# A change to a kernel

A Trainium2 kernel in raw Bass. Each change is traced through the code before it is run; then its result is given, and at the end why.

## The inputs

From the reference program:

~~~python
kernel_name = 'mk_seq_preln_d2_jaxref_r8_10c911'
~~~

The reference program's inputs, by name, type and shape:

~~~text
L0_attn_x: float32 [16, 512, 128]
L0_attn_Wq: float32 [128, 128]
L0_attn_Wk: float32 [128, 128]
L0_attn_Wv: float32 [128, 128]
L0_ffn_w_gate: int32 [384, 128]
L0_ffn_w_up: int32 [384, 128]
L0_ffn_w_down: int32 [128, 384]
L1_attn_mask: int32 [2, 256]
L1_attn_Wq: float32 [128, 128]
L1_attn_Wk: float32 [128, 128]
L1_attn_Wv: float32 [128, 128]
L1_attn_gq: float32 [8]
L1_attn_bq: float32 [8]
L1_attn_gk: float32 [8]
L1_attn_bk: float32 [8]
L1_attn_Wo: float32 [128, 128]
L1_attn_bo: float32 [128]
L1_ffn_norm_w: float32 [128]
L1_ffn_router_w: float32 [128, 8]
L1_ffn_w1: float32 [8, 128, 256]
L1_ffn_w3: float32 [8, 128, 256]
L1_ffn_w2: float32 [8, 256, 128]
~~~

## The kernel

This version passes the check below. Parts that the changes do not touch are left out, as marked.

~~~python
from contextlib import ExitStack
import concourse.bass as bass
from concourse import mybir
F32 = mybir.dt.float32
BF16 = mybir.dt.bfloat16
I32 = mybir.dt.int32
U32 = mybir.dt.uint32
ALU = mybir.AluOpType
ACT = mybir.ActivationFunctionType
X_AXIS = mybir.AxisListType.X
P = 128
BATCHES, SEQ, DIM = 16, 512, 128
TILES = SEQ // P
HEADS, HD = 16, 8
QUADS = HEADS // 4
STEPS = BATCHES * QUADS
HIDDEN = 384
EXPERTS, FF, LOOPS = 8, 256, 2
NEG = -1e30
RSQRT_SEED = float(0x5F3759DF)
ONE_TWICE = 1.0019378662109375
def due(count):
    return not isinstance(count, int) or count > 0
def at_most(count, total):
    return min(count, total) if isinstance(count, int) else count
def within(v, end):
    return not isinstance(v, int) or 0 <= v < end
class Chain:
    def __init__(self, eng, sem, start):
        self.eng, self.sem, self.start, self.n = eng, sem, start, 0
    def link(self, ins):
        self.n += 1
        ins.then_inc(self.sem, 1)
        self.eng.wait_ge(self.sem, self.start + self.n)
SEED_LINKS, CUBIC_LINKS, NEWTON_LINKS = 1, 4, 2
RSQRT_LINKS = SEED_LINKS + CUBIC_LINKS + NEWTON_LINKS
CUBIC = 0.375
def rsqrt_seed(c, y, v):
    c.link(c.eng.tensor_scalar(y.bitcast(I32), v.bitcast(I32), -0.5, RSQRT_SEED, ALU.mult, ALU.add))
def cubic_root(c, y, v, t):
    c.link(c.eng.tensor_tensor(t, y, y, ALU.mult))
    c.link(c.eng.tensor_tensor(t, v, t, ALU.mult))
def cubic_step(c, y, t):
    c.link(c.eng.scalar_tensor_tensor(t, t, -10.0 / 3.0, t, ALU.add, ALU.mult))
    c.link(c.eng.scalar_tensor_tensor(y, t, 5.0, y, ALU.add, ALU.mult))
def newton(c, y, v, t):
    e = c.eng
    c.link(e.tensor_tensor(t, y, y, ALU.mult))
    c.link(e.scalar_tensor_tensor(t, v, -0.5 * CUBIC ** 3, t, ALU.mult, ALU.mult))
    return e.scalar_tensor_tensor(y, t, 1.5 * CUBIC, y, ALU.add, ALU.mult)
def rsqrt(c, y, v, t):
    rsqrt_seed(c, y, v)
    cubic_root(c, y, v, t)
    cubic_step(c, y, t)
    return newton(c, y, v, t)
def tile_of(t, i):
    return t[:, bass.ds(i, 1), :].rearrange("p a d -> p (a d)")
class Norm:
    GROUP, PARTS, LINKS = 4, 12, 12
    def __init__(self, sb, sem, x, l0_added):
        n = self.GROUP * TILES
        self.x, self.l0_added = x, l0_added
        self.stats = sb("stats", [P, n, 6], F32)
        self.mean, self.rstd = sb("mean", [P, 2, n], F32), sb("rstd", [P, 2, n], F32)
        self.diff, self.m2, self.var, self.tmp = (sb(k, [P, n], F32) for k in ("diff", "m2", "var", "rtmp"))
        self.chain = sem("ln_chain")
    def part(self, e, g, s):
# ... lines 68 to 83 left out
        if s == 5:
            e.wait_ge(self.chain, base + 2)
            e.tensor_scalar(mean, mean, 0.5, None, ALU.mult)
            e.tensor_scalar(m2, m2, 1.0 / DIM, 1e-5, ALU.mult, ALU.add)
            e.scalar_tensor_tensor(diff, diff, 0.25, diff, ALU.mult, ALU.mult).then_inc(self.chain, 1)
# ... lines 89 to 106 left out
    def apply(self, e, dst, b):
        g, at = b // self.GROUP, TILES * (b % self.GROUP)
        for i in range(TILES):
            last = e.tensor_scalar(dst[:, i, :], tile_of(self.x, TILES * b + i), self.mean[:, g % 2, at + i:at + i + 1],
                                   self.rstd[:, g % 2, at + i:at + i + 1], ALU.subtract, ALU.mult)
        return last
CENTER_LINKS = 5 + RSQRT_LINKS
def centers(dve, chain, center, tiles, start=0):
# ... lines 115 to 120 left out
    c.link(dve.tensor_tensor(diff, even, odd, ALU.subtract))
    dve.tensor_scalar(nmean, nmean, -0.5, None, ALU.mult)
    dve.tensor_scalar(var, var, 1.0 / DIM, None, ALU.mult)
    c.link(dve.scalar_tensor_tensor(diff, diff, 0.25, diff, ALU.mult, ALU.mult))
    c.link(dve.tensor_tensor(var, var, diff, ALU.add))
    c.link(dve.tensor_scalar(var, var, 1e-5, None, ALU.add))
    c.link(rsqrt(c, rstd, var, diff))
    assert c.n == CENTER_LINKS
CHUNK, CHUNKS, EARLY_CHUNKS = 8, 8, 3
def load_chunk(sp, x, x_dram, x_in, k):
    own = slice(CHUNK * k, CHUNK * k + CHUNK)
    sp.dma_start(x[:, own, :], x_dram[:, own, :]).then_inc(x_in[k], 16)
def setup(nc, x, w, sides, ints, tri, kept, center, packed, heads, x_in, x_dram):
    L0 = 3
    n_mats = len(sides)
    with ExitStack() as ctx:
        raw = ctx.enter_context(nc.sbuf_tensor("raw", [P, n_mats, P], F32))
        rawi = ctx.enter_context(nc.sbuf_tensor("rawi", [P, 3 * len(ints), P], I32))
        rawf = ctx.enter_context(nc.sbuf_tensor("rawf", [P, 3 * len(ints), P], F32))
        ps = ctx.enter_context(nc.psum_tensor("ps_setup", [P, 2 + len(ints), 512], F32))
        def sem(name):
            return ctx.enter_context(nc.semaphore(name))
# ... lines 143 to 147 left out
        def _(sp):
            load_chunk(sp, x, x_dram, x_in, 0)
            for k, (_, src) in enumerate(sides):
                sp.dma_start(raw[:, k, :], src).then_inc(first_in if k < L0 else second_in, 16)
            for k in range(1, EARLY_CHUNKS):
                load_chunk(sp, x, x_dram, x_in, k)
# ... lines 154 to 218 left out
        def _(act):
            for k, (_, srcs) in enumerate(ints):
                for c in range(3):
                    act.dma_start(rawi[:, 3 * k + c, :], srcs[c]).then_inc(ints_in, 16)
            act.wait_ge(turned, 1)
            for k in range(L0):
                placed(lambda to, of: act.activation(to, of, ACT.Copy), k)
            for m, (dst, _) in enumerate(ints):
                act.wait_ge(turned, 3 + m)
                act.activation(dst, ps[:, 2 + m, 0:3 * P].rearrange("p (c d) -> p c d", c=3), ACT.Copy)
        @block.vector
        def _(dve):
# ... lines 231 to 242 left out
            dve.wait_ge(ints_in, 16 * 3 * len(ints))
            dve.tensor_scalar(rawf[:, :, :], rawi[:, :, :], 1.0 / 127.0, None, ALU.mult).then_inc(scaled, 1)
            dve.wait_ge(turned, 2)
            for k in range(L0, n_mats):
                placed(dve.tensor_copy, k)
class Opening:
    def __init__(self, sb, sem, x, x_dram, x_in, small, small_in, kept, center, deep):
        self.x, self.x_dram, self.x_in = x, x_dram, x_in
        self.small, self.small_in = small, small_in
        self.kept, self.center, self.deep = kept, center, deep
        self.wsum = sb("wsum", [P, len(deep), 2, 8], F32)
        self.rows_set, self.centered, self.stats_made = sem("rows_set"), sem("centered"), sem("stats_made")
        self.center_chain, self.deep_chain = sem("center_chain"), sem("deep_chain")
    def loads(self, sp):
        for k in range(EARLY_CHUNKS, CHUNKS):
            load_chunk(sp, self.x, self.x_dram, self.x_in, k)
        for dst, src in self.small:
            sp.dma_start(dst, src).then_inc(self.small_in, 16)
    def fills(self, dve):
# ... lines 262 to 276 left out
        c.link(last)
        c.link(dve.tensor_scalar(self.wsum[:, :, :, :], self.wsum[:, :, :, :], -1.0 / HD, None, ALU.mult))
        for k, m in enumerate(self.deep):
            each = m.rearrange("p (g e c) -> p g c e", e=HD, c=8)
            dve.tensor_tensor(each, each, self.wsum[:, k, :, :].unsqueeze(3).to_broadcast([P, 2, 8, HD]), ALU.add)
class Stage:
    def __init__(self, sync, tensor, scalar, vector, gpsimd, **signals):
        self.sync, self.tensor, self.scalar, self.vector, self.gpsimd = sync, tensor, scalar, vector, gpsimd
        self.signals = signals
def attention(nc, ctx, tag, ps, shared, x, w, kept, center, causal, after=None, opening=None):
    scale = 1.0 if causal else float(DIM) ** -0.5
    lead, split_lead = 2, 1 if causal else 2
    if True:
        def sb(name, shape, dt):
            return ctx.enter_context(nc.sbuf_tensor(tag + name, shape, dt))
        def sem(name):
            return ctx.enter_context(nc.semaphore(tag + name))
# ... lines 294 to 303 left out
        SLOTS = len(slots1)
        slot_at = {-(-16 * k // SLOTS): k for k in range(SLOTS)}
        QT, KT, vv, nought = kept["QT"], kept["KT"], kept["vv"], kept["nought"]
        xn, xnT, turnedT, rest, slots = (shared[k] for k in ("xn", "xnT", "turnedT", "rest", "slots"))
        OT, nmax, nrest, mrows, rec, ao = (shared[k] for k in ("OT", "nmax", "nrest", "mrows", "rec", "ao"))
        spread = nc.dram_tensor(tag + "spread", (2, 2, 2, 6, P // 2, SEQ), BF16, kind="Internal").ap()
        PT = shared["PT"][:, 0:2 * 4 * sum(widths)].rearrange("p (m n) -> p m n", m=2)
# ... lines 311 to 329 left out
        if causal:
# ... lines 331 to 334 left out
            masked = sem("masked")
        late = opening(sb, sem) if opening else None
        HEAD_LINKS = 2 + RSQRT_LINKS
        M_LINKS, SPLIT_LINKS = 3, 3
        def width(i):
            return P * (i + 1) if causal else SEQ
        def first(i):
            return P * i if causal else 0
        def ring(bank, m, k):
            return bank[(SLOTS * m + k) % len(bank)]
        def freed(bank, m, k):
            return SLOTS * m + k + 1 - len(bank)
        def weights_of(m, i, heads):
            at, n = 4 * sum(widths[:i]) + widths[i] * (2 * (heads[0] % 2) + heads[0] // 2), widths[i] * len(heads)
            return PT[:, m % 2, at:at + n]
        def misc(r, use):
            return ps[:, M[use % len(M)], :]
        def turned_max(r):
            return misc(r, 1).bitcast(BF16)[:, 0:P]
        def read_of(g, r, use):
            n, b, qd = 8 * g + r, 2 * g + r // 4, r % 4
            none = None, 0, False
            if use == 1:
                return mt_used, n, within(n - 1, STEPS)
# ... lines 359 to 371 left out
        def read_before(g, r, use):
            for k in range(4 * r + use - len(M), 4 * r + use - 33, -len(M)):
                sem_, count, live = read_of(g, k // 4, k % 4)
                if live:
                    return sem_, count
            return None, 0
        def sync(sp, steps):
            def step(g, r):
# ... lines 380 to 407 left out
        def tensor(pe, steps, us=range(16)):
            def step(g, r):
# ... lines 410 to 463 left out
                def misc_free(use):
                    sem_, count = read_before(g, r, use)
                    if due(count):
                        pe.wait_ge(sem_, count)
                    elif after:
                        pe.wait_ge(after.fin_chain, 2 * 2 * BATCHES)
                def max_rows():
                    misc_free(1)
                    pe.wait_ge(m_ready, n)
                    pe.transpose(turned_max(r), mcols[:, :], w["identb"][:, :])\
                      .then_inc(mt_made, 1)
                def turned(use, src):
                    for t in range(TILES):
                        mm = pe.transpose(misc(r, use)[:, t * P:(t + 1) * P], src(t), w["ident"][:, :])
                    return mm
                def projected(use, src, weights):
                    for t in range(TILES):
                        mm = pe.matmul(misc(r, use)[:, t * P:(t + 1) * P], src[:, t * P:(t + 1) * P], weights[:, :],
                                       start=True, stop=True)
                    return mm
                def query_key(use, a):
                    misc_free(use)
                    src, weights = xnT[:, (par + lead) % 2, :], w["wk" if a else "wq"]
                    if causal:
                        projected(use, src, weights).then_inc(qp_made, 1)
                    else:
                        pe.matmul(misc(r, use), weights[:, :], src, start=True, stop=True).then_inc(qp_made, 1)
                def passing(use):
# ... lines 492 to 496 left out
                    if qd == 0 and use == 3 and within(b + lead, BATCHES):
                        misc_free(use)
                        pe.wait_ge(xn_ready, b + lead + 1)
                        turned(use, lambda t: xn[:, t, :]).then_inc(xt_made, 1)
                    if qd == 1 and use in (0, 2) and within(b + lead, BATCHES):
                        if use == 0:
# ... lines 503 to 600 left out
                def variance(a):
                    return dve.tensor_reduce(gvar[:, 64 * a:64 * a + 64].rearrange("p (g c) -> p g c", c=8),
                                             squares[:, a, :].rearrange("p (g e c) -> p g c e", e=HD, c=8), X_AXIS, ALU.add)
# ... lines 604 to 673 left out
        def gpsimd(pool, steps):
            def step(g, r):
                n, b, qd = 8 * g + r, 2 * g + r // 4, r % 4
                par = (r // 4) % 2
                def placed(a, at, src):
                    to = slots[:, a, at, :]
                    return pool.tensor_copy(to, src[:, a, :].unsqueeze(1).to_broadcast([P, to.shape[1], SEQ]))
# ... lines 681 to 690 left out
                if qd == 0 and within(b + lead, BATCHES):
# ... lines 692 to 700 left out
                    mean, rstd = (center[k][:, bass.ds(4 * (b + lead), TILES)].unsqueeze(2).to_broadcast([P, TILES, DIM])
                                  for k in ("nmean", "rstd"))
                    c.link(pool.tensor_tensor(xn[:, :, :], x[:, bass.ds(4 * (b + lead), TILES), :], mean, ALU.add))
                    pool.tensor_tensor(xn[:, :, :], xn[:, :, :], rstd, ALU.mult).then_inc(xn_ready, 1)
                def split(a):
                    k = b + split_lead
# ... lines 707 to 749 left out
    def __init__(self, attn, ffn):
        self.fin_chain, self.parts_ready, self.written = attn["fin_chain"], attn["parts_ready"], attn["written"]
        self.xt_made = attn["xt_made"]
        self.centered, self.center_groups, self.x_added = ffn["centered"], ffn["center_groups"], ffn["x_added"]
        self.h_ready, self.chunks = ffn["h_ready"], BATCHES * HIDDEN // P
def swiglu_int(nc, ctx, ps, shared, x, w, center, before):
    CH = HIDDEN // P
    T, G, U, D = 0, (1, 3), (2, 4), (5, 6)
    CENTER_GROUPS = (0, 2, 14)
    def sb(name, shape, dt):
        return ctx.enter_context(nc.sbuf_tensor("ffn_" + name, shape, dt))
    def sem(name):
        return ctx.enter_context(nc.semaphore("ffn_" + name))
    norm = Norm(sb, sem, x, before["x_added"])
    xn, xnT, sg = sb("xn", [P, TILES, DIM], F32), sb("xnT", [P, 2, SEQ], F32), sb("sg", [P, 2, SEQ], F32)
    hT = shared["PT"][:, 0:2 * CH * SEQ].rearrange("p (r c t) -> p r c t", r=2, c=CH)
    xn_ready, t_made, t_used = sem("xn_ready"), sem("t_made"), sem("t_used")
# ... lines 767 to 769 left out
    def tensor(pe, b, c):
        r = b % 2
        if within(b, BATCHES):
# ... lines 773 to 775 left out
            if m == 1:
                pe.wait_ge(before["exp_done"], STEPS * 16)
            if due(m - 1):
                pe.wait_ge(h_ready, m - 1)
# ... lines 780 to 782 left out
        if c == 0 and within(b - 1, BATCHES):
            pe.wait_ge(h_ready, CH * b)
            if b == 1:
                pe.wait_ge(before["ot_ready"], 2 * BATCHES)
            if due(b - 1):
                pe.wait_ge(x_added, b - 1)
# ... lines 789 to 793 left out
        if c == 1 and within(b + 1, BATCHES):
            pe.wait_ge(xn_ready, b + 2)
            if b == -1:
                pe.wait_ge(before["s1_used"], STEPS * 16)
            if due(b + 1):
                pe.wait_ge(t_used, b + 1)
            for t in range(TILES):
                mm = pe.transpose(ps[:, T, t * P:(t + 1) * P], xn[:, t, :], w["ident"][:, :])
            mm.then_inc(t_made, 1)
    def scalar(act, b, c):
# ... lines 804 to 815 left out
    def normed(dve, b):
        if due(b):
            dve.wait_ge(t_made, b)
        norm.apply(dve, xn, b).then_inc(xn_ready, 1)
    def vector(dve, b, c):
        r = b % 2
# ... lines 822 to 835 left out
        if c == 2 and within(b - 1, BATCHES):
# ... lines 837 to 841 left out
            if b in CENTER_GROUPS[1:] + (BATCHES,):
# ... lines 843 to 845 left out
                dve.sem_inc(centered, 1)
    return Stage(None, tensor, scalar, vector, None, norm=norm, x_added=x_added, centered=centered, h_ready=h_ready,
                 center_groups=CENTER_GROUPS)
def middle(nc, x, w, sides0, sides1, kept, center, rows_in, opening):
    with ExitStack() as ctx:
        def sb(name, shape, dt):
            return ctx.enter_context(nc.sbuf_tensor("mid_" + name, shape, dt))
        def sem(name):
            return ctx.enter_context(nc.semaphore("mid_" + name))
        ps = ctx.enter_context(nc.psum_tensor("mid_ps", [P, 8, 512], F32))
        blank = sb("blank", [P, 512], F32)
        blanked, zeroed = sem("blanked"), sem("zeroed")
        shared = {k: sb(k, *v) for k, v in {
            "xn": ([P, TILES, DIM], F32), "xnT": ([P, 2, SEQ], F32), "turnedT": ([P, 2, SEQ], F32), "rest": ([P, 2, SEQ], F32),
            "slots": ([P, 2, 6, SEQ], BF16), "OT": ([P, SEQ], F32), "nmax": ([P, 2, 2, 2 * TILES], F32),
            "nrest": ([P, 2, 2 * TILES], F32), "mrows": ([P, 2, P], BF16), "rec": ([P, TILES * 4, 2], F32),
# ... lines 862 to 874 left out
        after = After(one, ffn.signals)
        second = attention(nc, ctx, "l1_", ps, shared, x, sides1, kept, center, causal=True, after=after)
        late = one["late"]
        LEAD_IN, ENTER = 8, 4
        block = ctx.enter_context(nc.Block())
        def lead_in(eng, program, b, c):
            k = 3 * (b - ENTER) + c
            if 0 <= k < 4 * LEAD_IN:
                program(eng, (k // 4 - LEAD_IN,), range(4 * (k % 4), 4 * (k % 4) + 4))
# ... lines 884 to 948 left out
                    g, s = (b + 5) // 4, 3 * ((b + 5) % 4) + c
                    if g < BATCHES // Norm.GROUP:
                        ffn.signals["norm"].part(dve, g, s)
            second.vector(dve, (0,), range(4))
            for c in (1, 2):
                ffn.vector(dve, BATCHES, c)
            second.vector(dve, (0,), range(4, 16))
            second.vector(dve, range(1, STEPS + 8))
        @block.gpsimd
        def _(pool):
            first.gpsimd(pool, (-8,))
            pool.memset(blank[:, :], 0.0).then_inc(blanked, 1)
            first.gpsimd(pool, range(-7, STEPS + 4))
            second.gpsimd(pool, range(-8, STEPS + 8))
def experts(nc, x, z, w, tri, ins, out, rows_in):
    IT = 8
    GROUPS = BATCHES * TILES // IT
    CHUNKS = 4
    SIDES = (LOOPS + 1) * GROUPS
    RING, HELD = 8, 8
    TURN, MULT, LAG = 6, 2, 8
    BANKS = 3
    STAGES = 20
    sizes = [1] + [2] * (GROUPS - 1) + [1]
    UNITS = len(sizes)
    first_of = [sum(sizes[:u]) for u in range(UNITS)]
    tiles_in = [2 * IT * n + EXPERTS - 1 for n in sizes]
    base_of = [sum(tiles_in[:u]) for u in range(UNITS + 1)]
    N = base_of[UNITS]
    PACK = 8
    words_in = [-(-n // PACK) for n in tiles_in]
    word_of = [sum(words_in[:u]) for u in range(UNITS + 1)]
    HT, MOST = IT * max(sizes), max(tiles_in)
    CAP = IT * max(sizes) * P
    unit_of = [max(u for u in range(UNITS) if first_of[u] <= k) for k in range(LOOPS * GROUPS)]
    EARLY = 2
    begin = {2: 0, 3: 14, 4: 29, 5: 47, 6: 63, 7: 78, 8: 95, 9: 115, 10: 135, 11: 157, 12: 179, 13: 201, 14: 223, 15: 246,
             16: 270, 17: 283, 18: 292, 19: 314, 20: 325}
    transfers = ("s0 s1 s2 s3 g8 s4 s5 g9 s6 g10 s7 g11 s8 g12 s9 g13 s10 g14 s11 s12 g15 s13 g16 s14 g17 g18 s15 "
                 "g19 g20 g21 g22 g23").split()
    def length(k):
        return 14 if k < GROUPS else 20 if k < LOOPS * GROUPS else 8
    def sides(n):
        return [(k, s) for k, at in begin.items() for s in range(STAGES) if at + s * length(k) // STAGES == n]
    def routes(k):
        return k < LOOPS * GROUPS
    def gathers(k):
        return k >= GROUPS
    def unit_at(n):
        return max(u for u in range(UNITS) if base_of[u] <= n)
    def stored_by(u, s):
        return 16 * sum(1 for n in range(base_of[u + 1]) if n % RING == s)
    with ExitStack() as ctx:
        def sb(name, shape, dt):
            return ctx.enter_context(nc.sbuf_tensor("moe_" + name, shape, dt))
        def sem(name):
            return ctx.enter_context(nc.semaphore("moe_" + name))
        rows_out = [nc.dram_tensor(f"rows_out{u}", [tiles_in[u] * P, DIM], F32, kind="Internal").ap() for u in range(UNITS)]
        ps = ctx.enter_context(nc.psum_tensor("moe_ps", [P, 8, 512], F32))
        GU, XHY, T, R = (0, 1, 2), (3, 4, 5), 6, 7
        X, H, Y = 0, P, P + FF
        psR = ps[:, R, 0:IT * EXPERTS].rearrange("p (t e) -> p t e", e=EXPERTS)
        psK = ps[:, R, IT * EXPERTS:(2 * IT + 1) * EXPERTS].rearrange("p (t e) -> p t e", e=EXPERTS)
        w13 = sb("w13", [P, EXPERTS, 2 * FF], F32)
        w2 = sb("w2", [P, EXPERTS, FF // P, DIM], F32)
        xin = sb("xin", [P, RING, DIM], F32)
        xinT = sb("xinT", [P, 2, P], F32)
        sg = sb("sg", [P, BANKS, FF], F32)
        h = sb("h", [P, 4, FF], F32)
        hT = sb("hT", [P, 2, FF], F32)
        y = sb("y", [P, RING, DIM], F32)
        words = sb("words", [1, word_of[UNITS]], I32)
        places = sb("places", [1, max(words_in), PACK], F32)
# ... lines 1022 to 1024 left out
        row_of = sb("row_of", [1, N], I32)
        keep_sel = sb("keep_sel", [P, GROUPS, 2, IT, EXPERTS], F32)
        keep_at = sb("keep_at", [P, GROUPS, 2, IT], F32)
        keep_w = sb("keep_w", [P, LOOPS, 2, GROUPS * IT], F32)
        scat_idx = sb("scat_idx", [P, LOOPS, 2, GROUPS * IT], I32)
        gat_idx = sb("gat_idx", [P, LOOPS, 2, GROUPS * IT], I32)
        stats = sb("stats", [P, IT, 6], F32)
        mean, diff, m2, var, rstd, tmp, ms = (
            sb(name, [P, IT], F32) for name in ("mean", "diff", "m2", "var", "rstd", "rtmp", "ms"))
        yg = sb("yg", [P, 3, 2, IT, DIM], F32)
        xn = sb("xn", [P, 3, IT, DIM], F32)
        zT = sb("zT", [P, IT * P], F32)
        lg, sh, sh2, pr, key, at = (
            sb(name, [P, IT, EXPERTS], F32) for name in ("lg", "sh", "sh2", "pr", "key", "at"))
        mx, tot, both, best = (sb(name, [P, IT], F32) for name in ("mx", "tot", "both", "best"))
        second = sb("second", [P, IT], F32)
        e2 = sb("e2", [P, IT], F32)
        selb = sb("selb", [P, IT + 1, EXPERTS], BF16)
        prod = sb("prod", [P, 2, IT, EXPERTS], F32)
        val = sb("val", [P, 2, IT], F32)
        cum = sb("cum", [P, IT + 1, EXPERTS], F32)
        run_sum = sb("run_sum", [P, EXPERTS], F32)
        region = sb("region", [P, EXPERTS], F32)
        iota_i = sb("iota_i", [P, MOST], I32)
        iota_f = sb("iota_f", [P, MOST], F32)
        reg_i = sb("reg_i", [P, EXPERTS], I32)
        fall_i = sb("fall_i", [P, EXPERTS], I32)
        full = sb("full", [P, EXPERTS, HT], F32)
        ntiles = sb("ntiles", [P, EXPERTS], F32)
        base = sb("base", [P, EXPERTS], F32)
        last_t = sb("last_t", [P, EXPERTS], F32)
        pair = sb("pair", [P, EXPERTS, EXPERTS], F32)
        passed = sb("passed", [1, MOST, EXPERTS], F32)
        shares = sb("shares", [1, MOST, EXPERTS], F32)
        tab = sb("tab", [1, 4, MOST], F32)
        move = sb("move", [P, EXPERTS], F32)
        moved = sb("moved", [P, 2 * IT, EXPERTS], F32)
        moved_by = sb("moved_by", [P, 2 * IT], F32)
        falling = sb("falling", [P, EXPERTS], F32)
        upper = sb("upper", [P, P], BF16)
        ones = sb("ones", [P, P], BF16)
        const, w_in = sem("const"), sem("w_in")
        x_loaded = [sem(f"x_loaded{s}") for s in range(RING)]
        y_stored = [sem(f"y_stored{s}") for s in range(RING)]
        step_done, x_copied = sem("step_done"), sem("x_copied")
        sg_ready, h_ready = sem("sg_ready"), sem("h_ready")
        h_copied, y_ready = sem("h_copied"), sem("y_ready")
        gathered = [sem(f"gathered{a}") for a in range(3)]
        scattered = [sem(f"scattered{a}") for a in range(3)]
        added, xn_ready, z_ready = sem("added"), sem("xn_ready"), sem("z_ready")
        t_made, t_used = sem("t_made"), sem("t_used")
        r_made = sem("r_made")
        shifted, second_ready = sem("shifted"), sem("second_ready")
        exp_ready, e2_ready = sem("exp_ready"), sem("e2_ready")
        sel_ready, k_made = sem("sel_ready"), sem("k_made")
        scat_ready, tables = sem("scat_ready"), sem("tables")
        x_done, out_done = sem("x_done"), sem("out_done")
        side_chain = sem("side_chain")
        def tiles_of(k):
            return IT * (k % GROUPS)
        def run(tile, side, behind):
            for k in range(EARLY):
                for s in range(STAGES):
                    side(k, s)
            for n in range(N + LAG + 1 + behind):
                tile(n)
                for k, s in sides(n - behind):
                    side(k, s)
            for k in range(EARLY + len(begin), SIDES):
                for s in range(STAGES):
                    side(k, s)
        def is_tile(v):
            return 0 <= v < N
        block = ctx.enter_context(nc.Block())
        @block.sync
        def _(sp):
            sp.dma_start(w13[:, :, 0:FF], ins["L1_ffn_w1"].rearrange("e d f -> d e f")).then_inc(w_in, 16)
            sp.dma_start(w13[:, :, FF:2 * FF], ins["L1_ffn_w3"].rearrange("e d f -> d e f")).then_inc(w_in, 16)
            for e in range(EXPERTS):
                sp.dma_start(w2[:, e, :, :], ins["L1_ffn_w2"][e].rearrange("(c f) d -> f c d", f=P)).then_inc(w_in, 16)
            for n in range(N):
                u = unit_at(n)
                if n == base_of[u]:
                    sp.wait_ge(tables, u + 1)
                    for k in range(first_of[u], first_of[u] + sizes[u]):
                        sp.wait_ge(scattered[k % 3], 16 * 2 * IT * (k // 3 + 1))
                row = sp.value_load(row_of[0:1, n:n + 1], min_val=0, max_val=EXPERTS * CAP - P)
                if n >= RING:
                    sp.wait_ge(step_done, n - RING + 1)
                sp.dma_start(xin[:, n % RING, :], rows_in[u % CHUNKS][bass.ds(row, P), :]).then_inc(x_loaded[n % RING], 16)
        @block.tensor
        def _(pe):
            pe.wait_ge(const, 3)
            held = [pe.alloc_register(f"expert{k}") for k in range(HELD)]
            word = pe.alloc_register("word")
            def expert(v):
                return pe.snap(held[v % HELD], min_val=0, max_val=EXPERTS - 1)
            def hold(n):
                u = unit_at(n)
                c, i = divmod(n - base_of[u], PACK)
                if i == 0:
                    pe.reg_load(word, words[0:1, word_of[u] + c:word_of[u] + c + 1])
                pe.reg_mov(held[n % HELD], (pe.snap(word, min_val=0, max_val=EXPERTS ** PACK - 1) >> (3 * i)) & (EXPERTS - 1))
            def tile(n):
                if n == 0:
                    pe.wait_ge(w_in, 16 * (2 + EXPERTS))
                bank, m = XHY[n % BANKS], n - BANKS
                if is_tile(m - LAG):
                    pe.wait_ge(y_ready, m - LAG + 1)
                v = n - TURN
                if is_tile(v):
                    if not is_tile(n - 1 - MULT):
                        pe.wait_ge(h_ready, v + 1)
                    for c in range(FF // P):
                        mm = pe.transpose(ps[:, bank, H + c * P:H + (c + 1) * P], h[:, v % 4, c * P:(c + 1) * P],
                                          w["ident"][:, :])
                v = n - MULT
                if is_tile(v):
                    pe.wait_ge(x_copied, v + 1)
                    if v >= BANKS:
                        pe.wait_ge(h_ready, v - BANKS + 1)
                    mm = pe.matmul(ps[:, GU[v % BANKS], :], xinT[:, v % 2, :],
# ... lines 1147 to 1161 left out
            def side(k, s):
                if not routes(k):
                    return
                if s in (5, 6):
                    a = s - 5
                    if gathers(k):
                        pe.wait_ge(added, k - GROUPS + 1)
                    else:
                        pe.wait_ge(z_ready, k + 1)
# ... lines 1171 to 1192 left out
        def _(act):
# ... lines 1194 to 1211 left out
                    act.wait_ge(y_ready, v + 1)
                    act.dma_start(rows_out[u][to:to + P, :], y[:, v % RING, :]).then_inc(y_stored[v % RING], 16)
            def side(k, s):
                if routes(k):
                    if s in (5, 6):
                        a = s - 5
                        if k >= 1:
                            act.wait_ge(r_made, k)
                        act.wait_ge(t_made, 2 * k + a + 1)
                        act.activation(zT[:, 4 * P * a:4 * P * (a + 1)], ps[:, T, :], ACT.Copy,
                                       scale=w["norm_w"][:, 0:1]).then_inc(t_used, 1)
                    if s == 13:
                        act.wait_ge(shifted, k + 1)
                        act.activation(pr[:, :, :], sh[:, :, :], ACT.Exp).then_inc(exp_ready, 1)
                        act.wait_ge(second_ready, k + 1)
                        act.activation(e2[:, :], second[:, :], ACT.Exp).then_inc(e2_ready, 1)
                elif s == 5:
                    t = tiles_of(k)
                    act.wait_ge(x_done, k - LOOPS * GROUPS + 1)
                    act.dma_start(out[:, t:t + IT, :], x[:, t:t + IT, :]).then_inc(out_done, 16)
            run(tile, side, 1)
            act.wait_ge(out_done, 16 * GROUPS)
        @block.gpsimd
        def _(pool):
            pool.iota(iota_i[:, :], [[1, MOST]], base=0, channel_multiplier=0)
            pool.iota(reg_i[:, :], [[CAP, EXPERTS]], base=0, channel_multiplier=0)
            pool.iota(fall_i[:, :], [[-1, EXPERTS]], base=EXPERTS, channel_multiplier=0)
            pool.memset(upper[:, :], 1.0)
            pool.memset(ones[:, :], 1.0).then_inc(const, 1)
            pool.wait_ge(const, 1)
            pool.affine_select(out=upper[:, :], in_=upper[:, :], compare_op=ALU.is_gt, fill=0.0, base=0,
                               pattern=[[1, P]], channel_multiplier=-1).then_inc(const, 1)
            def scatter(k):
                loop, t0, u = k // GROUPS, tiles_of(k), unit_of[k]
                pool.wait_ge(xn_ready, k + 1)
                pool.wait_ge(scat_ready, k + 1)
                for a in range(2):
                    for t in range(IT):
                        pool.indirect_dma_start(rows_in[u % CHUNKS],
                                                bass.IndirectOffsetOnAxis(ap=scat_idx[:, loop, a, t0 + t:t0 + t + 1], axis=0),
                                                xn[:, k % 3, t, :], None).then_inc(scattered[k % 3], 16)
            def gather(k):
                loop, t0, u = k // GROUPS - 1, tiles_of(k), unit_of[k - GROUPS]
                pool.wait_ge(tables, u + 1)
                for s in range(RING):
                    pool.wait_ge(y_stored[s], stored_by(u, s))
                if k >= GROUPS + 3:
                    pool.wait_ge(added, k - GROUPS - 2)
                for a in range(2):
                    for t in range(IT):
                        pool.indirect_dma_start(yg[:, k % 3, a, t, :], None, rows_out[u],
                                                bass.IndirectOffsetOnAxis(ap=gat_idx[:, loop, a, t0 + t:t0 + t + 1], axis=0))\
                            .then_inc(gathered[k % 3], 16)
            for name in transfers:
                if name[0] == "s":
                    scatter(int(name[1:]))
                else:
                    gather(int(name[1:]))
        @block.vector
        def _(dve):
            dve.wait_ge(const, 2)
            dve.tensor_copy(iota_f[:, :], iota_i[:, :])
            dve.tensor_copy(region[:, :], reg_i[:, :])
            dve.tensor_copy(falling[:, :], fall_i[:, :])
            dve.memset(selb[:, IT, :], 0.0)
            dve.memset(coded[:, :, :], 0.0)
            for i in range(PACK):
                dve.memset(places[:, :, i:i + 1], float(EXPERTS ** i))
            dve.memset(run_sum[:, :], 0.0).then_inc(const, 1)
            dve.wait_ge(const, 3)
            c = Chain(dve, side_chain, 0)
            def tile(n):
                v = n - MULT
                if is_tile(v):
                    dve.wait_ge(sg_ready, v + 1)
                    dve.tensor_tensor(h[:, v % 4, :], ps[:, GU[v % BANKS], FF:2 * FF], sg[:, v % BANKS, :], ALU.mult)\
                       .then_inc(h_ready, 1)
                v = n - LAG
                if is_tile(v):
                    if is_tile(n - TURN) and not is_tile(n - MULT):
                        dve.wait_ge(h_copied, n - TURN + 1)
                    dve.wait_ge(step_done, n + 1)
                    if v >= RING:
                        dve.wait_ge(y_stored[v % RING], 16 * (v // RING))
                    dve.tensor_copy(y[:, v % RING, :], ps[:, XHY[n % BANKS], Y:Y + DIM]).then_inc(y_ready, 1)
            def over(t):
                return t[:, :].unsqueeze(2).to_broadcast([P, IT, EXPERTS])
            def each_tile(t, n=IT):
                return t.unsqueeze(1).to_broadcast([P, n, EXPERTS])
            def add_rows(k, a, t0):
                for t in range(t0, t0 + IT // 2):
                    at_t = tiles_of(k) + t
                    last = dve.scalar_tensor_tensor(z[:, at_t, :], yg[:, k % 3, a, t, :],
                                                    keep_w[:, k // GROUPS - 1, a, at_t:at_t + 1], z[:, at_t, :],
                                                    ALU.mult, ALU.add)
                return last
            def bn(src):
                for t in range(IT):
                    last = dve.bn_stats(stats[:, t, :], src[:, t, :])
                return last
            def moments():
                even, odd = stats[:, :, 1], stats[:, :, 4]
                dve.tensor_tensor(mean[:, :], even, odd, ALU.add)
                dve.tensor_tensor(m2[:, :], stats[:, :, 2], stats[:, :, 5], ALU.add)
                c.link(dve.tensor_tensor(diff[:, :], even, odd, ALU.subtract))
                dve.tensor_scalar(mean[:, :], mean[:, :], 0.5, None, ALU.mult)
                dve.tensor_scalar(m2[:, :], m2[:, :], 1.0 / DIM, None, ALU.mult)
                c.link(dve.scalar_tensor_tensor(diff[:, :], diff[:, :], 0.25, diff[:, :], ALU.mult, ALU.mult))
                c.link(dve.tensor_tensor(var[:, :], m2[:, :], diff[:, :], ALU.add))
            def choose(dst, scores, top):
                c.link(dve.tensor_tensor(key[:, :, :], scores, over(top), ALU.is_equal))
                c.link(dve.tensor_tensor(key[:, :, :], key[:, :, :], each_tile(falling[:, :]), ALU.mult))
                c.link(dve.tensor_reduce(best[:, :], key[:, :, :], X_AXIS, ALU.max))
                c.link(dve.tensor_tensor(dst, key[:, :, :], over(best), ALU.is_equal))
            def side(k, s):
                t0 = tiles_of(k)
                xs, zs = x[:, t0:t0 + IT, :], z[:, t0:t0 + IT, :]
                if gathers(k):
                    if s == 0:
                        dve.wait_ge(gathered[k % 3], 16 * 2 * IT * ((k - GROUPS) // 3 + 1))
                        add_rows(k, 0, 0)
                    if s == 1:
                        c.link(add_rows(k, 0, IT // 2))
                    if s == 2:
                        add_rows(k, 1, 0)
                    if s == 3:
                        add_rows(k, 1, IT // 2).then_inc(added, 1)
                        dve.wait_ge(added, k - GROUPS + 1)
                    if s == 4 and not routes(k):
                        dve.tensor_tensor(xs, xs, zs, ALU.add).then_inc(x_done, 1)
                    if s == 4 and routes(k):
                        c.link(bn(zs))
                    if s == 5 and routes(k):
                        moments()
                        c.link(dve.tensor_tensor(ms[:, :], mean[:, :], mean[:, :], ALU.mult))
                        c.link(dve.scalar_tensor_tensor(var[:, :], var[:, :], 1e-6, ms[:, :], ALU.add, ALU.add))
                else:
                    if s == 0:
                        c.link(bn(xs))
                    if s == 1:
                        moments()
                        c.link(dve.tensor_scalar(m2[:, :], var[:, :], 1e-5, None, ALU.add))
                    if s == 2:
                        rsqrt_seed(c, rstd[:, :], m2[:, :])
                        cubic_root(c, rstd[:, :], m2[:, :], tmp[:, :])
                    if s == 3:
                        cubic_step(c, rstd[:, :], tmp[:, :])
                        c.link(newton(c, rstd[:, :], m2[:, :], tmp[:, :]))
                    if s == 4:
                        c.link(dve.tensor_tensor(var[:, :], var[:, :], rstd[:, :], ALU.mult))
                        for t in range(IT):
                            last = dve.tensor_scalar(zs[:, t, :], xs[:, t, :],
                                                     mean[:, t:t + 1], rstd[:, t:t + 1], ALU.subtract, ALU.mult)
                        last.then_inc(z_ready, 1)
                        dve.wait_ge(z_ready, k + 1)
                    if s == 5:
                        c.link(dve.tensor_tensor(var[:, :], var[:, :], rstd[:, :], ALU.mult))
                        c.link(dve.tensor_scalar(var[:, :], var[:, :], 1e-6, None, ALU.add))
                if not routes(k):
                    return
                if s == 6:
                    rsqrt_seed(c, rstd[:, :], var[:, :])
                    cubic_root(c, rstd[:, :], var[:, :], tmp[:, :])
                if s == 7:
                    cubic_step(c, rstd[:, :], tmp[:, :])
                if s == 8:
                    c.link(newton(c, rstd[:, :], var[:, :], tmp[:, :]))
                if s in (16, 17):
                    if s == 16 and k >= 3:
                        dve.wait_ge(scattered[k % 3], 16 * 2 * IT * (k // 3))
                    for t in range(IT // 2 * (s - 16), IT // 2 * (s - 15)):
                        last = dve.tensor_scalar(xn[:, k % 3, t, :], zs[:, t, :], rstd[:, t:t + 1], None, ALU.mult)
                    if s == 17:
                        last.then_inc(xn_ready, 1)
                        dve.wait_ge(xn_ready, k + 1)
                sel = keep_sel[:, k % GROUPS, :, :, :]
                if s == 9:
                    dve.wait_ge(r_made, k + 1)
                    c.link(dve.tensor_tensor(lg[:, :, :], psR, over(rstd), ALU.mult))
                    c.link(dve.tensor_reduce(mx[:, :], lg[:, :, :], X_AXIS, ALU.max))
                    dve.tensor_tensor(sh[:, :, :], lg[:, :, :], over(mx), ALU.subtract).then_inc(shifted, 1)
                if s == 10:
                    choose(sel[:, 0, :, :], lg[:, :, :], mx)
                if s == 11:
                    dve.wait_ge(shifted, k + 1)
                    c.link(dve.scalar_tensor_tensor(sh2[:, :, :], sel[:, 0, :, :], -3.4e38, sh[:, :, :], ALU.mult, ALU.add))
                    dve.tensor_reduce(second[:, :], sh2[:, :, :], X_AXIS, ALU.max).then_inc(second_ready, 1)
                if s == 12:
                    dve.wait_ge(second_ready, k + 1)
                    choose(sel[:, 1, :, :], sh2[:, :, :], second)
                    dve.tensor_tensor(selb[:, 0:IT, :], sel[:, 0, :, :], sel[:, 1, :, :], ALU.add).then_inc(sel_ready, 1)
                if s == 14:
                    dve.wait_ge(exp_ready, k + 1)
                    c.link(dve.tensor_reduce(tot[:, :], pr[:, :, :], X_AXIS, ALU.add))
                    c.link(dve.reciprocal(val[:, 0, :], tot[:, :]))
                    dve.wait_ge(e2_ready, k + 1)
                    c.link(dve.tensor_tensor(val[:, 1, :], e2[:, :], val[:, 0, :], ALU.mult))
                if s == 15:
                    c.link(dve.scalar_tensor_tensor(both[:, :], val[:, 0, :], 1e-9, val[:, 1, :], ALU.add, ALU.add))
                    c.link(dve.reciprocal(both[:, :], both[:, :]))
                    dve.tensor_tensor(keep_w[:, k // GROUPS, :, t0:t0 + IT], val[:, :, :],
                                      both[:, :].unsqueeze(1).to_broadcast([P, 2, IT]), ALU.mult)
                if s == 18:
                    dve.wait_ge(k_made, k + 1)
                    c.link(dve.tensor_tensor(cum[:, :, :], psK, each_tile(run_sum[:, :], IT + 1), ALU.add))
                    dve.tensor_copy(run_sum[:, :], cum[:, IT, :])
                    c.link(dve.tensor_tensor(at[:, :, :], cum[:, 0:IT, :], each_tile(region[:, :]), ALU.add))
                if s == 19:
                    where = keep_at[:, k % GROUPS, :, :]
                    c.link(dve.tensor_tensor(prod[:, :, :, :], sel,
                                             at[:, :, :].unsqueeze(1).to_broadcast([P, 2, IT, EXPERTS]), ALU.mult))
                    c.link(dve.tensor_reduce(where, prod[:, :, :, :], X_AXIS, ALU.add))
                    dve.tensor_copy(scat_idx[:, k // GROUPS, :, t0:t0 + IT], where).then_inc(scat_ready, 1)
                    dve.wait_ge(scat_ready, k + 1)
                    if k + 1 == first_of[unit_of[k]] + sizes[unit_of[k]]:
                        make_tables(unit_of[k])
            def make_tables(u):
# ... lines 1429 to 1431 left out
                def per(t, n, k=P):
                    return t.unsqueeze(1).to_broadcast([k, n, EXPERTS])
                c.link(dve.tensor_scalar(full_u, iota_f[:, 0:ht].unsqueeze(1).to_broadcast([P, EXPERTS, ht]),
                                         float(P), None, ALU.mult))
                c.link(dve.tensor_tensor(full_u, count.unsqueeze(2).to_broadcast([P, EXPERTS, ht]), full_u, ALU.is_gt))
                c.link(dve.tensor_reduce(ntiles[:, :], full_u, X_AXIS, ALU.add))
# ... lines 1438 to 1443 left out
                c.link(dve.tensor_tensor(shares_u, passed_u, per(ntiles[0:1, :], n_tiles, 1), ALU.mult))
                expert, before, live, row = (tab[:, a, 0:n_tiles] for a in range(4))
                dve.tensor_reduce(before, shares_u, X_AXIS, ALU.add)
                c.link(dve.tensor_reduce(expert, passed_u, X_AXIS, ALU.add))
                c.link(dve.tensor_tensor(before, iota_f[0:1, 0:n_tiles], before, ALU.subtract))
                dve.tensor_scalar(before, before, float(P), None, ALU.mult)
                dve.tensor_scalar(live, expert, EXPERTS - 0.5, None, ALU.is_lt)
                c.link(dve.tensor_scalar(row, expert, float(CAP), None, ALU.mult))
                c.link(dve.tensor_tensor(row, row, before, ALU.add))
                own = slice(base_of[u], base_of[u] + n_tiles)
                dve.tensor_tensor(row_of[0:1, own], row, live, ALU.mult)
# ... lines 1455 to 1461 left out
                for k in range(first_of[u], first_of[u] + n_it):
                    g, t0 = k % GROUPS, tiles_of(k)
                    keep = keep_sel[:, g, :, :, :].rearrange("p a t e -> p (a t) e")
                    c.link(dve.tensor_tensor(moved[:, :, :], keep, per(move[:, :], 2 * IT), ALU.mult))
                    c.link(dve.tensor_reduce(moved_by[:, :], moved[:, :, :], X_AXIS, ALU.add))
                    last = dve.tensor_tensor(gat_idx[:, k // GROUPS, :, t0:t0 + IT], keep_at[:, g, :, :],
                                             moved_by[:, :].rearrange("p (a t) -> p a t", a=2), ALU.add)
                    if k + 1 < first_of[u] + n_it:
# ... lines 1470 to 1473 left out
def two_layers(nc, ins, out):
    with ExitStack() as ctx:
        def sb(name, shape, dt):
            return ctx.enter_context(nc.sbuf_tensor(name, shape, dt))
# ... lines 1478 to 1506 left out
        rows_in = [nc.dram_tensor(f"rows_in{a}", [EXPERTS * 16 * P, DIM], F32, kind="Internal").ap() for a in range(4)]
        with ExitStack() as both:
# ... lines 1509 to 1513 left out
            center = {
                "stats": both.enter_context(nc.sbuf_tensor("center_stats", [P, BATCHES * TILES, 6], F32)),
                "nmean": both.enter_context(nc.sbuf_tensor("center_nmean", [P, BATCHES * TILES], F32)),
                "rstd": both.enter_context(nc.sbuf_tensor("center_rstd", [P, BATCHES * TILES], F32)),
                "var": both.enter_context(nc.sbuf_tensor("center_var", [P, BATCHES * TILES], F32)),
                "diff": both.enter_context(nc.sbuf_tensor("center_diff", [P, BATCHES * TILES], F32)),
            }
            kept = {k: both.enter_context(nc.sbuf_tensor(k, *v)) for k, v in shapes.items()}
            x_in = [both.enter_context(nc.semaphore(f"x_in{k}")) for k in range(8)]
            small_in = both.enter_context(nc.semaphore("small_in"))
# ... lines 1524 to 1533 left out
_INS = ['L0_attn_x', 'L0_attn_Wq', 'L0_attn_Wk', 'L0_attn_Wv', 'L0_ffn_w_gate', 'L0_ffn_w_up', 'L0_ffn_w_down',
        'L1_attn_Wq', 'L1_attn_Wk', 'L1_attn_Wv', 'L1_attn_gq', 'L1_attn_bq', 'L1_attn_gk', 'L1_attn_bk',
        'L1_attn_Wo', 'L1_attn_bo', 'L1_ffn_norm_w', 'L1_ffn_router_w', 'L1_ffn_w1', 'L1_ffn_w3', 'L1_ffn_w2']
def kernel(**inputs):
# ... lines 1538 to 1543 left out
    for name in _INS:
        a = _np.ascontiguousarray(inputs[name])
        arrays[f"in_{name}_dram"] = a
        args[name] = nc.dram_tensor(f"in_{name}_dram", a.shape, _mybir.dt.from_np(a.dtype), kind="ExternalInput").ap()
    out = nc.dram_tensor("out_0_dram", (BATCHES, SEQ, DIM), F32, kind="ExternalOutput").ap()
# ... lines 1549 to 1552 left out
~~~

## The check

Each version is built for the chip and then run in the instruction-level simulator with its race detector on. The run must end, and the outputs must be finite and agree with the reference within bounds. A version can fail by a data race, a semaphore race, a deadlock, NaN or inf, wrong values, a read of memory that it has not written, or a refusal by the build. The simulator fills memory that was never written with NaN and refuses most reads of bytes that still belong to an earlier tile.

## Change 1, to the kernel above

~~~diff
--- before.py
+++ after.py
@@ -982,6 +982,7 @@
     CAP = IT * max(sizes) * P
     unit_of = [max(u for u in range(UNITS) if first_of[u] <= k) for k in range(LOOPS * GROUPS)]
     EARLY = 2
+    FLIGHT = 2
     begin = {2: 0, 3: 14, 4: 29, 5: 47, 6: 63, 7: 78, 8: 95, 9: 115, 10: 135, 11: 157, 12: 179, 13: 201, 14: 223, 15: 246,
              16: 270, 17: 283, 18: 292, 19: 314, 20: 325}
     transfers = ("s0 s1 s2 s3 g8 s4 s5 g9 s6 g10 s7 g11 s8 g12 s9 g13 s10 g14 s11 s12 g15 s13 g16 s14 g17 g18 s15 "
@@ -1069,8 +1070,8 @@
         step_done, x_copied = sem("step_done"), sem("x_copied")
         sg_ready, h_ready = sem("sg_ready"), sem("h_ready")
         h_copied, y_ready = sem("h_copied"), sem("y_ready")
-        gathered = [sem(f"gathered{a}") for a in range(3)]
-        scattered = [sem(f"scattered{a}") for a in range(3)]
+        gathered = [[sem(f"gathered{a}_{f}") for f in range(FLIGHT)] for a in range(3)]
+        scattered = [[sem(f"scattered{a}_{f}") for f in range(FLIGHT)] for a in range(3)]
         added, xn_ready, z_ready = sem("added"), sem("xn_ready"), sem("z_ready")
         t_made, t_used = sem("t_made"), sem("t_used")
         r_made = sem("r_made")
@@ -1107,7 +1108,8 @@
                 if n == base_of[u]:
                     sp.wait_ge(tables, u + 1)
                     for k in range(first_of[u], first_of[u] + sizes[u]):
-                        sp.wait_ge(scattered[k % 3], 16 * 2 * IT * (k // 3 + 1))
+                        for landed in scattered[k % 3]:
+                            sp.wait_ge(landed, 16 * 2 * IT // FLIGHT * (k // 3 + 1))
                 row = sp.value_load(row_of[0:1, n:n + 1], min_val=0, max_val=EXPERTS * CAP - P)
                 if n >= RING:
                     sp.wait_ge(step_done, n - RING + 1)
@@ -1247,9 +1249,12 @@
                 pool.wait_ge(scat_ready, k + 1)
                 for a in range(2):
                     for t in range(IT):
+                        landed, before = scattered[k % 3][t % FLIGHT], (2 * IT * (k // 3) + IT * a + t) // FLIGHT
+                        if before > 0:
+                            pool.wait_ge(landed, 16 * before)
                         pool.indirect_dma_start(rows_in[u % CHUNKS],
                                                 bass.IndirectOffsetOnAxis(ap=scat_idx[:, loop, a, t0 + t:t0 + t + 1], axis=0),
-                                                xn[:, k % 3, t, :], None).then_inc(scattered[k % 3], 16)
+                                                xn[:, k % 3, t, :], None).then_inc(landed, 16)
             def gather(k):
                 loop, t0, u = k // GROUPS - 1, tiles_of(k), unit_of[k - GROUPS]
                 pool.wait_ge(tables, u + 1)
@@ -1259,9 +1264,12 @@
                     pool.wait_ge(added, k - GROUPS - 2)
                 for a in range(2):
                     for t in range(IT):
+                        landed, before = gathered[k % 3][t % FLIGHT], (2 * IT * ((k - GROUPS) // 3) + IT * a + t) // FLIGHT
+                        if before > 0:
+                            pool.wait_ge(landed, 16 * before)
                         pool.indirect_dma_start(yg[:, k % 3, a, t, :], None, rows_out[u],
                                                 bass.IndirectOffsetOnAxis(ap=gat_idx[:, loop, a, t0 + t:t0 + t + 1], axis=0))\
-                            .then_inc(gathered[k % 3], 16)
+                            .then_inc(landed, 16)
             for name in transfers:
                 if name[0] == "s":
                     scatter(int(name[1:]))
@@ -1328,7 +1336,8 @@
                 xs, zs = x[:, t0:t0 + IT, :], z[:, t0:t0 + IT, :]
                 if gathers(k):
                     if s == 0:
-                        dve.wait_ge(gathered[k % 3], 16 * 2 * IT * ((k - GROUPS) // 3 + 1))
+                        for landed in gathered[k % 3]:
+                            dve.wait_ge(landed, 16 * 2 * IT // FLIGHT * ((k - GROUPS) // 3 + 1))
                         add_rows(k, 0, 0)
                     if s == 1:
                         c.link(add_rows(k, 0, IT // 2))
@@ -1378,7 +1387,8 @@
                     c.link(newton(c, rstd[:, :], var[:, :], tmp[:, :]))
                 if s in (16, 17):
                     if s == 16 and k >= 3:
-                        dve.wait_ge(scattered[k % 3], 16 * 2 * IT * (k // 3))
+                        for landed in scattered[k % 3]:
+                            dve.wait_ge(landed, 16 * 2 * IT // FLIGHT * (k // 3))
                     for t in range(IT // 2 * (s - 16), IT // 2 * (s - 15)):
                         last = dve.tensor_scalar(xn[:, k % 3, t, :], zs[:, t, :], rstd[:, t:t + 1], None, ALU.mult)
                     if s == 17:
~~~

### Trace

1. Hunks in order.
 - Constant `FLIGHT = 2` in `experts`.
 - `gathered` and `scattered` become 3 lists of 2 semaphores each, so 6 + 6 instead of 3 + 3.
 - SP, at a unit's first tile, waits on both semaphores of `scattered[k % 3]` for `16 * 2 * IT // FLIGHT * (k // 3 + 1)`.
 - Pool `scatter`: picks `scattered[k % 3][t % FLIGHT]`, waits for `16 * before` if positive, and increments `landed`. It reads `xn` and `scat_idx` and writes `rows_in`.
 - Pool `gather`: the same with `gathered` and `(k - GROUPS) // 3`. It reads `rows_out` and `gat_idx` and writes `yg`.
 - DVE `side`, s == 0: waits on both `gathered` semaphores.
 - DVE `side`, s == 16: waits on both `scattered` semaphores before overwriting `xn`.
 No tile, bank, shape or address changes.

2. Names and Python. `FLIGHT` is assigned in the body of `experts` before the semaphore lists and before every nested function that reads it. `landed, before = scattered[k % 3][t % FLIGHT], (…) // FLIGHT` parses as a two-element tuple. Does the new `before` shadow anything needed? It is local to `scatter` and `gather`; `make_tables` has its own `before` in another function. `experts` has no parameter of that name. The names `scattered0_0` to `scattered2_1` and `gathered0_0` to `gathered2_1` are distinct. Closed.

3. Semaphore space. The printed list in `experts` is: const and w_in 2, x_loaded and y_stored 16, step_done to y_ready 6, gathered 6, scattered 6, added to z_ready 3, t_made, t_used and r_made 3, shifted to e2_ready 4, sel_ready and k_made 2, scat_ready and tables 2, x_done and out_done 2, side_chain 1. The total is 53. The Trainium skill's overview gives 256 hardware semaphores per NeuronCore; of the 256 on the core some are reserved. What `two_layers` still holds at that point is in left-out lines, so the full total cannot be formed, but growth is only 6.

4. Scatter counts by hand, IT = 8.
 - k=0, a=0: t=0 gives f=0, before = 0, no wait. t=1 gives f=1, before = 1//2 = 0, no wait. t=2 gives f=0, before 1, wait 16; one increment of 16 was issued on it. t=3 gives f=1, before 1. t=7 gives f=1, before 3; t = 1, 3 and 5 were issued.
 - k=0, a=1: t=0 gives (8+0)//2 = 4; t = 0, 2, 4 and 6 of a=0 were issued. t=7 gives 15//2 = 7, and f=1 has had 4 + 3 = 7. The total after is 8 per semaphore, that is 128.
 - k=3, same list 0: t=0 gives 16//2 = 8, wait 128, issued 8.
 - k=15, a=1, t=7: (80+15)//2 = 47, issued 5*8 + 7 = 47. The final value is 48*16 = 768.
 Does the order of `transfers` break the count? Scatters appear as s0, s1, … s15 in rising order, so on list k%3 exactly k//3 earlier scatters precede. Every wait equals what has already been issued.

5. Gather counts. GROUPS = 16*4//8 = 8, so k = 8..23. k=8 uses list 2, (k-8)//3 = 0; k=9 list 0, 0; k=10 list 1, 0; k=11 list 2, 1. The middle k=16 uses list 1, 8//3 = 2; earlier users of list 1 are 10 and 13, two. The last k=23 uses list 2, 15//3 = 5; earlier are 8, 11, 14, 17, 20, five. At k=23, a=0, t=0: before = 80//2 = 40 = 5*8. The order g8, g9, … g23 in `transfers` is rising too. Correct.

6. Can a wait be met by the wrong increments? The Trainium skill's DMA page warns that two DMAs in flight on one semaphore let an intermediate value be filled by the later one's engines. Here a DMA on a semaphore is issued only after the full count of all earlier ones on it, by the same issuing queue's wait. At most one is in flight per semaphore, so `16 * before` can only mean all earlier ones landed. The two in flight are on different semaphores, f=0 and f=1. Each increment stays 16.

7. DVE wait for gathers. `16*2*IT//FLIGHT` evaluates left to right: 256//2 = 128, times ((k-8)//3 + 1). For k=8 both need 128, which is 8 DMAs each, 16 in all. For k=23 both need 768, matching 48. Could increments of k+3 satisfy it? Those come after `pool.wait_ge(added, k + 3 - GROUPS - 2)`, meaning `added` >= k-7, which DVE raises at s == 3 of k, after this wait. Also the first DMA of k+3 on each semaphore waits for its full prior count. Every `yg[:, k % 3]` byte, both parities of t and both a, is covered by the pair of waits.

8. DVE reuse of `xn[:, k % 3]`, s == 16, k >= 3: 128*(k//3). k=3 needs 128 on both, so all 16 scatters of k=0 have read. k=15 needs 640 = 5*128. k=14 on list 2 needs 512, and users 2, 5, 8 and 11 give four times 128. The loop over both semaphores stands before the first `tensor_scalar` into `xn`. Closed.

9. SP. For k=0: 128 on both semaphores of list 0. For unit 1, k=1 and 2: lists 1 and 2, 128 each. The last unit, k=15: 768. If Pool has already begun k+3, the value may be above, but Pool itself waited for the earlier total before that first increment, so SP's passage still implies the data of k landed. The reads of `rows_in` therefore stay behind every scatter of their iterations.

10. Could the added Pool waits close a cycle? Each waits only for DMAs that Pool itself issued earlier; the DMA page states that DMA engines do not wait on semaphores, so these finish without help from another engine. Pool's other waits (`const`, `tables`, `y_stored`, `added`, `xn_ready`, `scat_ready`) keep their values and positions. No producer of them gains a wait on something later in Pool's list: SP and DVE await the same transfers as before. Pool merely reaches each point later. No deadlock follows.

11. Does the slower Pool expose an unguarded access? `rows_in[u % 4]` is rewritten by unit 4, first at s7, behind g10 in the list. Gather 8 of unit 0 already waits for `y_stored` counts of all of unit 0's tiles, which depend on its `xin` loads. That chain is in semaphores and unchanged. The index tiles `scat_idx` and `gat_idx` are per-iteration columns. The new waits only add order among DMAs.

12. Unseen users. Lines 1147-1161, 1171-1192, 1194-1211, 1429-1431, 1438-1443, 1455-1461 and 1470-1473 are left out; a `wait_ge(gathered[...])` there would now receive a list. All printed uses are converted, and the roles of both semaphores (arrival for DVE, arrival for SP, reuse of `xn`) are complete without another.

13. Weighing. No fault is found. The riskiest access is DVE's read of `yg` in `add_rows` after a split count, closed by `for landed in gathered[k % 3]: dve.wait_ge(landed, 16 * 2 * IT // FLIGHT * ((k - GROUPS) // 3 + 1))`, whose 128 per round equals the 8 DMAs per parity. The forecast is a pass; the remaining doubt is an unseen use or the semaphore total.

Verdict before the run: it passes the check (chance of passing: 95 in 100).

### Result

The version passed the check. It also gave the right result on a Trainium2 chip.

## Why change 1 passed

A near version failed with a semaphore race:

~~~text
SemaphoreRace: Pool (I-47573) waits for semaphore $230 moe_scattered0 >= 16, which can be met by Pool (I-47567) (incremented it to 16) and also by Pool (I-47570) (incremented it to 32): on hardware the wait may pass after either.
~~~

From that version to this one (the hunks that bear on the fault; 2 others are left out):

~~~diff
--- before.py
+++ after.py
@@ -1071,6 +1071,6 @@
         sg_ready, h_ready = sem("sg_ready"), sem("h_ready")
         h_copied, y_ready = sem("h_copied"), sem("y_ready")
-        gathered = [sem(f"gathered{a}") for a in range(3)]
-        scattered = [sem(f"scattered{a}") for a in range(3)]
+        gathered = [[sem(f"gathered{a}_{f}") for f in range(FLIGHT)] for a in range(3)]
+        scattered = [[sem(f"scattered{a}_{f}") for f in range(FLIGHT)] for a in range(3)]
         added, xn_ready, z_ready = sem("added"), sem("xn_ready"), sem("z_ready")
         t_made, t_used = sem("t_made"), sem("t_used")
@@ -1247,12 +1248,12 @@
                 pool.wait_ge(xn_ready, k + 1)
                 pool.wait_ge(scat_ready, k + 1)
-                before = 16 * 2 * IT * (k // 3)
                 for a in range(2):
                     for t in range(IT):
-                        if IT * a + t >= FLIGHT:
-                            pool.wait_ge(scattered[k % 3], before + 16 * (IT * a + t - FLIGHT + 1))
+                        landed, before = scattered[k % 3][t % FLIGHT], (2 * IT * (k // 3) + IT * a + t) // FLIGHT
+                        if before > 0:
+                            pool.wait_ge(landed, 16 * before)
                         pool.indirect_dma_start(rows_in[u % CHUNKS],
                                                 bass.IndirectOffsetOnAxis(ap=scat_idx[:, loop, a, t0 + t:t0 + t + 1], axis=0),
-                                                xn[:, k % 3, t, :], None).then_inc(scattered[k % 3], 16)
+                                                xn[:, k % 3, t, :], None).then_inc(landed, 16)
             def gather(k):
                 loop, t0, u = k // GROUPS - 1, tiles_of(k), unit_of[k - GROUPS]
@@ -1262,12 +1263,12 @@
                 if k >= GROUPS + 3:
                     pool.wait_ge(added, k - GROUPS - 2)
-                before = 16 * 2 * IT * ((k - GROUPS) // 3)
                 for a in range(2):
                     for t in range(IT):
-                        if IT * a + t >= FLIGHT:
-                            pool.wait_ge(gathered[k % 3], before + 16 * (IT * a + t - FLIGHT + 1))
+                        landed, before = gathered[k % 3][t % FLIGHT], (2 * IT * ((k - GROUPS) // 3) + IT * a + t) // FLIGHT
+                        if before > 0:
+                            pool.wait_ge(landed, 16 * before)
                         pool.indirect_dma_start(yg[:, k % 3, a, t, :], None, rows_out[u],
                                                 bass.IndirectOffsetOnAxis(ap=gat_idx[:, loop, a, t0 + t:t0 + t + 1], axis=0))\
-                            .then_inc(gathered[k % 3], 16)
+                            .then_inc(landed, 16)
             for name in transfers:
                 if name[0] == "s":
@@ -1336,5 +1337,6 @@
                 if gathers(k):
                     if s == 0:
-                        dve.wait_ge(gathered[k % 3], 16 * 2 * IT * ((k - GROUPS) // 3 + 1))
+                        for landed in gathered[k % 3]:
+                            dve.wait_ge(landed, 16 * 2 * IT // FLIGHT * ((k - GROUPS) // 3 + 1))
                         add_rows(k, 0, 0)
                     if s == 1:
~~~

The place most open to failure is the throttle that allows at most two transfers in flight for each ring index. Its waits name intermediate totals.

In the near version each ring index had one semaphore. `scatter(0)` issued t = 0 and t = 1, then at t = 2 waited for `before + 16 * (IT * a + t - FLIGHT + 1)`, which is 16. Both transfers were outstanding. The message gives exactly this shape: `moe_scattered0 >= 16` can be met by the increment to 16 or by the one to 32. The instructions are likely t = 0, t = 1 and the wait before t = 2.

The deciding rule is the message's: a wait must not be satisfiable by either of two unordered increments. The Trainium skill's DMA page gives the ground: engines finish independently, so two DMAs sharing a semaphore can fill an intermediate count together.

Here `landed` is `scattered[k % 3][t % FLIGHT]`, and `pool.wait_ge(landed, 16 * before)` demands everything already issued on that semaphore. Before t = 2 that is only t = 0. At k = 15, a = 1, t = 7 it is 47 transfers, (80 + 15) // 2. The gathers use the same form. DVE then waits for 128 per round on both semaphores, 8 transfers each, 16 in all.

The original kernel had no intermediate waits on these semaphores, only full totals per round.

The trace in hindsight. The forecast was right. Step 6 decided it: at most one transfer is outstanding per semaphore, so an intermediate total has one meaning. Steps 4 and 5 supply the counts, and recounting gives the same values: 47 before the last scatter, 768 at the end, 40 before `g23` starts.



Step 12 rested on left-out lines and step 3 could form only a partial semaphore total, 53 in `experts`. The build and the run settle both doubts: no unseen use of the lists broke, and the semaphores fit. The chip's right result is reported separately and covers only the runs made there.

To carry over. When a change limits DMAs in flight by waiting on intermediate semaphore totals, check at each wait that every increment of that semaphore which it does not count is ordered after the wait or after the increments that it counts; with two unordered transfers in flight, as here, a semaphore for each gives that.
